# Attention stage: score matmuls issued two steps ahead in halves, with ring jobs assigned to steps by cost

A Trainium2 kernel in raw Bass, reviewed for correctness before it was run.

## The reference

~~~python
import numpy as np
import jax
import jax.numpy as jnp
def _softmax(x, axis=-1):
    return jax.nn.softmax(x, axis=axis)
def _gelu(x):
    return jax.nn.gelu(x, approximate=True)
def _silu(x):
    return jax.nn.silu(x)
def _sigmoid(x):
    return jax.nn.sigmoid(x)
def _layernorm(x, axis=-1, eps=1e-05):
    m = jnp.mean(x, axis=axis, keepdims=True)
    v = jnp.var(x, axis=axis, keepdims=True)
    return (x - m) / jnp.sqrt(v + eps)
def _scatter_add(tgt, idx, src, axis=0):
    return tgt.at[idx].add(src)
def _segment_sum(src, seg, n):
    return jax.ops.segment_sum(src, seg, n)
kernel_name = 'mk_macaron_d1_jaxref_r8_a1b366'
def setup_inputs(seed: int=0):
    np.random.seed(seed)
    _w = jnp.asarray
    def _L0_attn_setup():
        import jax, jax.numpy as jnp
        import numpy as np
        import math
        B, L, D, H = (32, 64, 512, 32)
        HD = D // H
        key = jax.random.key(seed)
        ks = jax.random.split(key, 9)
        s = 1.0 / math.sqrt(D)
        return {'x': jax.random.normal(ks[0], (B, L, D), jnp.float32), 'Wq': jax.random.normal(ks[1], (D, D), jnp.float32) * s, 'bq': jax.random.normal(ks[2], (D,), jnp.float32) * s, 'Wk': jax.random.normal(ks[3], (D, D), jnp.float32) * s, 'bk': jax.random.normal(ks[4], (D,), jnp.float32) * s, 'Wv': jax.random.normal(ks[5], (D, D), jnp.float32) * s, 'bv': jax.random.normal(ks[6], (D,), jnp.float32) * s, 'Wo': jax.random.normal(ks[7], (D, D), jnp.float32) * s, 'bo': jax.random.normal(ks[8], (D,), jnp.float32) * s}
    _L0_attn_in = _L0_attn_setup()
    def _L0_ffn_setup():
        import jax, jax.numpy as jnp
        import numpy as np
        B, T, D_IN, D_OUT = (8, 256, 512, 512)
        N_LORAS, RANK = (16, 32)
        SCALING = 1.0
        key = jax.random.key(seed)
        ks = jax.random.split(key, 8)
        std = 1.0 / D_IN ** 0.5
        x = jax.random.normal(ks[0], (B, T, D_IN), dtype=jnp.float32)
        idx = jax.random.randint(ks[1], (B,), 0, N_LORAS)
        gate = jax.nn.one_hot(idx, N_LORAS, dtype=jnp.float32)
        kernel = jax.random.normal(ks[2], (D_IN, D_OUT), dtype=jnp.float32) * std
        bias = jnp.zeros((D_OUT,), dtype=jnp.float32)
        lora_A = jax.random.normal(ks[3], (N_LORAS, RANK, D_IN), dtype=jnp.float32) * std
        lora_B = jax.random.normal(ks[4], (N_LORAS, D_OUT, RANK), dtype=jnp.float32) * 0.01
        lora_A_shared = jax.random.normal(ks[5], (RANK, D_IN), dtype=jnp.float32) * std
        lora_B_shared = jax.random.normal(ks[6], (D_OUT, RANK), dtype=jnp.float32) * 0.01
        return {'x': x, 'gate': gate, 'kernel': kernel, 'bias': bias, 'lora_A': lora_A, 'lora_B': lora_B, 'lora_A_shared': lora_A_shared, 'lora_B_shared': lora_B_shared}
    _L0_ffn_in = _L0_ffn_setup()
    _d = {'L0_attn_x': _L0_attn_in['x'], 'L0_attn_Wq': _L0_attn_in['Wq'], 'L0_attn_bq': _L0_attn_in['bq'], 'L0_attn_Wk': _L0_attn_in['Wk'], 'L0_attn_bk': _L0_attn_in['bk'], 'L0_attn_Wv': _L0_attn_in['Wv'], 'L0_attn_bv': _L0_attn_in['bv'], 'L0_attn_Wo': _L0_attn_in['Wo'], 'L0_attn_bo': _L0_attn_in['bo'], 'L0_ffn_gate': _L0_ffn_in['gate'], 'L0_ffn_kernel': _L0_ffn_in['kernel'], 'L0_ffn_bias': _L0_ffn_in['bias'], 'L0_ffn_lora_A': _L0_ffn_in['lora_A'], 'L0_ffn_lora_B': _L0_ffn_in['lora_B'], 'L0_ffn_lora_A_shared': _L0_ffn_in['lora_A_shared'], 'L0_ffn_lora_B_shared': _L0_ffn_in['lora_B_shared']}
    _x0 = _d['L0_attn_x']
    _d['L0_attn_x'] = jax.random.normal(jax.random.fold_in(jax.random.key(seed), 1), (2, 1024, 512), dtype=_x0.dtype)
    del _x0
    return _d
def reference(L0_attn_x, L0_attn_Wq, L0_attn_bq, L0_attn_Wk, L0_attn_bk, L0_attn_Wv, L0_attn_bv, L0_attn_Wo, L0_attn_bo, L0_ffn_gate, L0_ffn_kernel, L0_ffn_bias, L0_ffn_lora_A, L0_ffn_lora_B, L0_ffn_lora_A_shared, L0_ffn_lora_B_shared):
    def _L0_attn_ref(x, Wq, bq, Wk, bk, Wv, bv, Wo, bo):
        import jax, jax.numpy as jnp
        import numpy as np
        import math
        B, L, D, H = (32, 64, 512, 32)
        HD = D // H
        b, l, d = x.shape
        h, hd = (H, HD)
        q = (x @ Wq.T + bq).reshape(b, l, h, hd).transpose(0, 2, 1, 3)
        k = (x @ Wk.T + bk).reshape(b, l, h, hd).transpose(0, 2, 1, 3)
        v = (x @ Wv.T + bv).reshape(b, l, h, hd).transpose(0, 2, 1, 3)
        scores = jnp.einsum('bhqd,bhkd->bhqk', q, k) / math.sqrt(hd)
        causal = jnp.tril(jnp.ones((l, l), bool))
        scores = jnp.where(causal, scores, -jnp.inf)
        att = jax.nn.softmax(scores, axis=-1)
        out = jnp.einsum('bhqk,bhkd->bhqd', att, v)
        out = out.transpose(0, 2, 1, 3).reshape(b, l, d)
        return out @ Wo.T + bo
    def _L0_ffn_ref(x, gate, kernel, bias, lora_A, lora_B, lora_A_shared, lora_B_shared):
        import jax, jax.numpy as jnp
        import numpy as np
        B, T, D_IN, D_OUT = (8, 256, 512, 512)
        N_LORAS, RANK = (16, 32)
        SCALING = 1.0
        base_out = jnp.matmul(x, kernel) + bias
        b = gate.shape[0]
        x_flat = x.reshape(b, -1, x.shape[-1])
        A_eff = jnp.einsum('bn,nri->bri', gate, lora_A)
        B_eff = jnp.einsum('bn,nor->bor', gate, lora_B)
        Ax = jnp.einsum('bri,bti->btr', A_eff, x_flat)
        delta_flat = jnp.einsum('bor,btr->bto', B_eff, Ax)
        Ax_s = jnp.einsum('ri,bti->btr', lora_A_shared, x_flat)
        delta_flat = delta_flat + jnp.einsum('or,btr->bto', lora_B_shared, Ax_s)
        delta = delta_flat.reshape(x.shape[:-1] + (kernel.shape[-1],))
        return base_out + (SCALING * delta).astype(base_out.dtype)
    x = L0_attn_x
    x = x + 0.5 * _L0_ffn_ref(_layernorm(x, axis=-1), L0_ffn_gate, L0_ffn_kernel, L0_ffn_bias, L0_ffn_lora_A, L0_ffn_lora_B, L0_ffn_lora_A_shared, L0_ffn_lora_B_shared)
    x = x + _L0_attn_ref(_layernorm(x, axis=-1), L0_attn_Wq, L0_attn_bq, L0_attn_Wk, L0_attn_bk, L0_attn_Wv, L0_attn_bv, L0_attn_Wo, L0_attn_bo)
    x = x + 0.5 * _L0_ffn_ref(_layernorm(x, axis=-1), L0_ffn_gate, L0_ffn_kernel, L0_ffn_bias, L0_ffn_lora_A, L0_ffn_lora_B, L0_ffn_lora_A_shared, L0_ffn_lora_B_shared)
    return x
_drawn_inputs = setup_inputs
def setup_inputs(seed=0):
    import zlib
    import numpy as np
    out = dict(_drawn_inputs(seed))
    spreads = {'L0_ffn_bias': (0.0, 0.1)}
    factors = {'L0_attn_bq': 8.0, 'L0_attn_bk': 8.0}
    for name, (base, spread) in spreads.items():
        noise = np.random.default_rng([zlib.crc32(name.encode()), seed]).standard_normal(out[name].shape)
        drawn = base * np.exp(spread * noise) if base else spread * noise
        out[name] = jnp.asarray(drawn.astype(out[name].dtype))
    for name, factor in factors.items():
        out[name] = (out[name] * factor).astype(out[name].dtype)
    return out
~~~

## The kernel before

This version passed the check below.

Parts that the change does not touch are left out, as marked.

~~~python
from contextlib import ExitStack
import concourse.bass as bass
from concourse import mybir
F32 = mybir.dt.float32
F32R = mybir.dt.float32r
BF16 = mybir.dt.bfloat16
ALU = mybir.AluOpType
ACT = mybir.ActivationFunctionType
AX = mybir.AxisListType
P = 128
D = 512
NI = D // P
HD = 16
HEADS = D // HD
TOK = 2048
SEQ = 1024
BATCH = TOK // SEQ
CH = 512
CT = CH // P
NCH = TOK // CH
GROUPS = 8
GT = TOK // GROUPS // P
GC = GROUPS // NCH
LORAS = 16
RANK = 32
LCH = LORAS * RANK // P
EPS = 1e-5
FMIN = -3.0e38
HG = 4
NG = HEADS // HG
UNITS = BATCH * NG
VC = HD + 1
PARTS = 3
TERMS = [(0, 0), (0, 1), (0, 2), (1, 0), (1, 1), (2, 0)]
KROWS = HD * len(TERMS)
SROWS = KROWS + 2
NPACK = 3
LOADS = 3 * len(TERMS) + 1
QT = SEQ // P
STEPS = [(c, kt) for c in range(2) for kt in range(CT * (c + 1))]
NS = len(STEPS)
DIAG = [s for s, (c, kt) in enumerate(STEPS) if kt >= CT * c]
PBUF = 3
class Events:
    def __init__(self, sem, step=1, ahead=0):
        self.sem, self.step, self.ahead = sem, step, ahead
    def __getitem__(self, n):
        return self.sem, (n + (self.ahead + 1)) * self.step
def give_ahead(eng, events):
    for e in events:
        if e.ahead:
            eng.sem_inc(e.sem, e.ahead * e.step)
def project(pe, psum, left, right, done):
    terms = [(0, 1), (1, 0), (0, 0)]
    for n, (a, b) in enumerate(terms):
        for ic in range(NI):
            last = pe.matmul(psum, left(a, ic), right(b, ic), start=(n == 0 and ic == 0),
                             stop=(n == len(terms) - 1 and ic == NI - 1))
    last.then_inc(done, 1)
def build(nc, x, wqT, wkT, wvT, woT, bq, bk, bv, bo, gate, ffn_w, ffn_b, lora_a, lora_b, lora_as, lora_bs, out):
    with ExitStack() as whole:
        def dram(name, shape, dt):
            return nc.dram_tensor(name, shape, dt, kind="Internal").ap()
# ... lines 64 to 69 left out
        ident = whole.enter_context(nc.sbuf_tensor("ident", [P, P], F32))
        causal = whole.enter_context(nc.sbuf_tensor("causal", [P, CH], F32))
        ps = whole.enter_context(nc.psum_tensor("ps", [P, 8, 512], F32))
        small = whole.enter_context(nc.sbuf_tensor("small", [P, 8], F32))
# ... lines 74 to 79 left out
def stage_0(nc, ps, ident, causal, neg_half, eps, gate, lora_a, lora_b, lora_scr):
    with ExitStack() as ctx:
        def sb(name, shape, dt=F32):
            return ctx.enter_context(nc.sbuf_tensor(name, shape, dt))
        def sem(name):
            return ctx.enter_context(nc.semaphore(name))
# ... lines 86 to 93 left out
        HALF = GROUPS // 2
        block = ctx.enter_context(nc.Block())
        @block.sync
        def _(sp):
            sp.dma_start(gate_rows[:, :, :], gate.rearrange("(c p) b -> p c b", p=P)).then_inc(gate_in, 16)
            sp.dma_start(ab[:, 0, :, :], lora_a.rearrange("(c p) d -> p c d", p=P)).then_inc(a_in, 16)
            sp.dma_start(ab[:, 1, :, :], lora_b.rearrange("(c p) d -> p c d", p=P)).then_inc(b_in, 16)
            for half in range(2):
                for f in range(2):
                    sp.wait_ge(eff_taken, 2 * half + f + 1)
                    dst = lora_scr[half * HALF:(half + 1) * HALF, :, f * D:(f + 1) * D]
                    sp.dma_start(dst.rearrange("b r d -> (b r) d"), eff[:, half, f, :]).then_inc(eff_out, 16)
            sp.wait_ge(eff_out, 16 * 4)
        @block.gpsimd
        def _(pool):
# ... lines 109 to 114 left out
            pool.affine_select(out=ident[:, :], in_=ident[:, :], compare_op=ALU.not_equal, fill=1.0, base=0,
                               pattern=[[-1, P]], channel_multiplier=1).then_inc(consts, 1)
            pool.affine_select(out=causal[:, CH - P:CH], in_=causal[:, CH - P:CH], compare_op=ALU.is_ge,
                               fill=FMIN, base=0, pattern=[[-1, P]], channel_multiplier=1).then_inc(consts, 1)
            for n in range(P // RANK):
# ... lines 120 to 123 left out
        def _(dve):
            dve.wait_ge(zeroed, 3 + P // RANK)
            dve.wait_ge(gate_in, 16)
            for c in range(LCH):
                dve.tensor_tensor(spread[:, c, :, :],
                                  delta[:, :].unsqueeze(1).to_broadcast([P, GROUPS, RANK]),
                                  gate_rows[:, c, :].unsqueeze(2).to_broadcast([P, GROUPS, RANK]),
                                  ALU.mult).then_inc(spread_ok, 1)
            for half in range(2):
                for f in range(2):
                    n = 2 * half + f
                    dve.wait_ge(eff_made, n + 1)
                    dve.tensor_copy(eff[:, half, f, :], ps[:, n, :]).then_inc(eff_taken, 1)
        @block.tensor
        def _(pe):
            pe.wait_ge(spread_ok, LCH)
            for half in range(2):
                for f, arrived in enumerate((a_in, b_in)):
                    pe.wait_ge(arrived, 16)
                    for c in range(LCH):
                        g = spread[:, c, half * HALF:(half + 1) * HALF, :].rearrange("p b r -> p (b r)")
                        last = pe.matmul(ps[:, 2 * half + f, :], g, ab[:, f, c, :], start=(c == 0),
                                         stop=(c == LCH - 1))
                    last.then_inc(eff_made, 1)
def stage_a(nc, ps, ident, neg_half, eps, x, wqT, wkT, wvT, bq, bk, bv, bo, ffn_w, ffn_b, lora_as, lora_bs,
            lora_scr, x1_scr, q_scr, k_scr, v_scr):
    with ExitStack() as ctx:
        every = []
        def sb(name, shape, dt=F32):
            return ctx.enter_context(nc.sbuf_tensor("a_" + name, shape, dt))
        def events(name, step=1, ahead=0):
            every.append(Events(ctx.enter_context(nc.semaphore("a_" + name)), step, ahead))
            return every[-1]
        w_qkv = [[sb(f"w_{n}{h}", [P, NI, D], F32R) for h in range(2)] for n in "qkv"]
        w_ffn = sb("w_ffn", [P, NI, D])
# ... lines 159 to 164 left out
        x_n = sb("x_n", [P, CT, D])
        x_t = [sb(f"x_t{h}", [P, NI, CH], F32R) for h in range(2)]
        x1 = sb("x1", [P, CT, D])
        x1_b = sb("x1_b", [P, 2, D])
        stats, moments = sb("stats", [P, 2, CT, 6]), sb("moments", [P, 2, CT, 2])
        var_eps, rstd = sb("var_eps", [P, 2, CT]), sb("rstd", [P, 2, CT])
        qk = sb("qk", [P, 2, CH])
        rest = sb("rest", [P, 2, CH])
        parts = sb("parts", [P, 2, PARTS, CH], BF16)
        v_tile = sb("v_tile", [P, 2, HEADS, VC])
        biases = sb("biases", [P, 3, D])
# ... lines 176 to 198 left out
        def _(sp):
# ... lines 200 to 213 left out
            def chunk(i, last):
                row, half = i // 2, i % 2
                if not last:
                    sp.wait_ge(*norm_ok[0][i * CT + CT - 1])
                    sp.wait_ge(*xb_made[i * CT + CT - 1])
# ... lines 219 to 227 left out
                for t in range(CT):
                    sp.wait_ge(*v_taken[i * CT + t])
                    dst = v_scr[bass.ds(row * NG, NG), bass.ds(half * CH + t * P, P), :].rearrange("g p v -> p g v")
                    src = v_tile[:, t % 2, :, :].rearrange("p (g h) v -> p g (h v)", g=NG)
                    sp.dma_start(dst, src).then_inc(v_out[t % 2].sem, 16)
                for j in range(2 * NI):
                    scr = (q_scr, k_scr)[j // NI]
                    sp.wait_ge(*qk_cut[i * 2 * NI + j])
                    dst = scr[:, bass.ds(row * D + (j % NI) * P, P), bass.ds(half * CH, CH)].rearrange("s p n -> p s n")
                    sp.dma_start(dst, parts[:, j % 2, :, :]).then_inc(parts_out[j % 2].sem, 16)
            with sp.Fori(0, NCH - 1) as i:
                chunk(i, False)
            chunk(NCH - 1, True)
            for n in range(2):
                sp.wait_ge(*x1_out[n][NCH * CT // 2 - 1])
# ... lines 243 to 245 left out
        def _(pool):
# ... lines 247 to 266 left out
            def chunk(i, last):
# ... lines 268 to 271 left out
                store_x1(i, CT - 1)
                if not last:
                    for t in range(CT):
                        rstd_of(0, i + 1, t)
# ... lines 276 to 280 left out
            with pool.Fori(0, NCH - 1) as i:
                chunk(i, False)
            chunk(NCH - 1, True)
        @block.scalar
        def _(act):
# ... lines 286 to 321 left out
        def _(dve):
# ... lines 323 to 357 left out
            def chunk(i, last):
# ... lines 359 to 377 left out
                v_sum(i, CT - 1)
                if not last:
                    dve.wait_ge(*x_loaded[i + 1])
                for j in range(2 * NI):
# ... lines 382 to 384 left out
                    if j:
                        third_part(i, j - 1)
                    if not last and j < CT:
                        norm(0, i + 1, j, x_in[:, j, :])
                    if not last and 2 <= j < CT + 2:
                        norm_out(0, i + 1, j - 2, x_in[:, j - 2, :])
                third_part(i, 2 * NI - 1)
# ... lines 392 to 402 left out
            with dve.Fori(0, NCH - 1) as i:
                chunk(i, False)
            chunk(NCH - 1, True)
        @block.tensor
        def _(pe):
            pe.wait_ge(*shared_in[0])
            pe.wait_ge(*w_cut[2])
            def turn(i, n):
                ln, t = n // CT, n % CT
                pe.wait_ge(*norm_ok[ln][i * CT + t])
                pe.wait_ge(*t_cut[i * 2 * CT + n - 2])
                for ic in range(NI):
                    mm = pe.transpose(ps[:, 2 + n % 2, ic * P:(ic + 1) * P], x_n[:, t, ic * P:(ic + 1) * P], ident[:, :])
                mm.then_inc(turned.sem, 1)
            def rows(t):
                return lambda h, ic: x_t[h][:, ic, t * P:(t + 1) * P]
            def ffn(i, t):
                pe.wait_ge(*t_cut[i * 2 * CT + t])
                pe.wait_ge(*eff_cut[i * GC * NI + (t // GT + 1) * NI - 1])
                pe.wait_ge(*qk_taken[i * 2 * NI - CT + t])
                project(pe, ps[:, 4 + t, :], rows(t), lambda h, ic: w_eff[t // GT][h][:, ic, :], ffn_made.sem)
            def v_rows(i, t):
                pe.wait_ge(*t_cut[i * 2 * CT + CT + t])
                pe.wait_ge(*ffn_taken[i * CT + t])
                project(pe, ps[:, 4 + t, :], rows(t), lambda h, ic: w_qkv[2][h][:, ic, :], v_made.sem)
            def chunk(i):
                for g in range(GC):
                    pe.wait_ge(*factors_in[g][i])
                    for ic in range(NI):
                        n = g * NI + ic
                        pe.wait_ge(*sum_made[i * GC * NI + n - 2])
                        pe.matmul(ps[:, n % 2, :], factors[g][:, ic * P:(ic + 1) * P], factors[g][:, D:2 * D],
                                  start=True, stop=True).then_inc(eff_made.sem, 1)
                for t in range(CT):
                    turn(i, t)
                for t in range(CT):
                    ffn(i, t)
                    if t >= 2:
                        turn(i, CT + t - 2)
                v_rows(i, 0)
                turn(i, 2 * CT - 2)
                v_rows(i, 1)
                v_rows(i, 2)
                turn(i, 2 * CT - 1)
                v_rows(i, 3)
                for j in range(2 * NI):
                    at = j % NI * P
                    if j < CT:
                        pe.wait_ge(*v_taken[i * CT + j])
                    else:
                        pe.wait_ge(*qk_taken[i * 2 * NI + j - CT])
                    project(pe, ps[:, 4 + j % 4, :], lambda h, ic: w_qkv[j // NI][h][:, ic, at:at + P],
                            lambda h, ic: x_t[h][:, ic, :], qk_made.sem)
            with pe.Fori(0, NCH) as i:
                chunk(i)
def score_jobs():
    first = [("max", 0, h, q, 0, (q + 1) * P) for q in range(CT) for h in range(HG)]
    second = []
    for q in range(CT):
        for h in range(HG):
            second += [("max", 1, h, q, 0, CH), ("max", 1, h, q, CH, (q + 1) * P)]
    return first, second
def stage_b(nc, ps, ident, causal, q_scr, k_scr, v_scr, o_scr):
    with ExitStack() as ctx:
        every = []
        def sb(name, shape, dt=F32):
            return ctx.enter_context(nc.sbuf_tensor("b_" + name, shape, dt))
        def events(name, step=1, ahead=0):
            every.append(Events(ctx.enter_context(nc.semaphore("b_" + name)), step, ahead))
            return every[-1]
        S_BANK, O_BANK, RING, NRING = 0, 4, 5, 3
        q_pack = [sb(f"q_pack{n}", [SROWS, 2, HG, CH], BF16) for n in range(NPACK)]
        k_pack = [sb(f"k_pack{n}", [SROWS, HG, SEQ], BF16) for n in range(NPACK)]
        v_pack = [sb(f"v_pack{n}", [P, QT, HG * VC]) for n in range(NPACK)]
        probs = sb("probs", [P, PBUF, HG, CH])
        top = sb("top", [P, 4, HG * CT])
        neg_top = sb("neg_top", [HG * CT, 2, 2, P], BF16)
        o_t = sb("o_t", [P, 2, CH])
        inv = sb("inv", [P, 2, HG * CT])
        o_rows = sb("o_rows", [P, 2, HG * CT, HD])
        first, second = score_jobs()
        HOLD = 3
        ring = [("turn", 1)] + first + [("out", 0), ("turn", 0)] + second + [("out", 1)]
        J = len(ring)
        ring_start = first + [("turn", 0)] + second
        J0 = len(ring_start)
        EMPTY = (20, 36)
        slot = [n + sum(n >= e for e in EMPTY) for n in range(J)]
        SLOTS = J + len(EMPTY)
        SHIFT = -J0 % NRING
        assert SLOTS % NRING == 0
        def bank(n):
            return RING + slot[n] % NRING
        def earlier(n):
            s = slot[n]
            while True:
                s -= NRING
                if s < 0:
                    return slot.index(s + SLOTS) - J
                if s in slot:
                    return slot.index(s)
        def ring_of(more):
            return ring if more else [("turn", 1), ("out", 0), ("out", 1)]
        loaded = [events(f"loaded{n}", 16 * LOADS) for n in range(NPACK)]
        ones_ok = events("ones_ok", NPACK * 2 + 1)
        ring_made, ring_taken = events("ring_made"), events("ring_taken", ahead=NRING)
        top_ok, neg_hi = events("top_ok"), events("neg_hi")
        neg_in = [events(f"neg_in{c}", 32, 1) for c in range(2)]
        s_made, s_taken = events("s_made"), events("s_taken", ahead=2)
        masked = events("masked")
        pv_made = events("pv_made", ahead=PBUF)
        o_taken = events("o_taken", ahead=1)
        inv_ok = events("inv_ok")
        o_out = [events(f"o_out{c}", 16, 1) for c in range(2)]
        waited = events("waited")
        block = ctx.enter_context(nc.Block())
        TRIPLES = (UNITS - 2) // NPACK
        def over_units(eng, unit):
            with eng.Fori(0, TRIPLES) as i:
                for r in range(NPACK):
                    unit(i * NPACK + r, r, i, True, True)
            for u in range(TRIPLES * NPACK, UNITS):
                unit(u, u % NPACK, u // NPACK, u + 1 < UNITS, u + 2 < UNITS)
        @block.sync
        def _(sp):
            def load(u, r):
                rows = HG * HD
                for n, (q_part, k_part) in enumerate(TERMS):
                    at = slice(n * HD, (n + 1) * HD)
                    for c in range(2):
                        src = q_scr[q_part, bass.ds(u * rows, rows), c * CH:(c + 1) * CH].rearrange("(h d) n -> d h n", h=HG)
                        sp.dma_start(q_pack[r][at, c, :, :], src).then_inc(loaded[r].sem, 16)
                    src = k_scr[k_part, bass.ds(u * rows, rows), :].rearrange("(h d) n -> d h n", h=HG)
                    sp.dma_start(k_pack[r][at, :, :], src).then_inc(loaded[r].sem, 16)
                src = v_scr[bass.ds(u, 1), :, :].rearrange("a (t p) v -> p (a t) v", p=P)
                sp.dma_start(v_pack[r][:, :, :], src).then_inc(loaded[r].sem, 16)
            def neg_rows(u, r, c, taken):
                sp.wait_ge(*taken)
                for part in range(2):
                    sp.dma_start(q_pack[r][KROWS + part:KROWS + part + 1, c, :, :].rearrange("a h n -> a (h n)"),
                                 neg_top[:, c, part, :]).then_inc(neg_in[c].sem, 16)
            def store(u, c, taken):
                sp.wait_ge(*taken)
                dst = o_scr[bass.ds(u, 1), c * CH:(c + 1) * CH, :].rearrange("a (t p) v -> p (a t) v", p=P)
                sp.dma_start(dst, o_rows[:, c, :, :].rearrange("p (t h) d -> p t (h d)", t=CT)).then_inc(o_out[c].sem, 16)
            def unit(u, r, i, more, more2):
                neg_rows(u, r, 1, ring_taken[u * J + (J0 + ring.index(("turn", 1)))])
                if more2:
                    sp.wait_ge(*pv_made[u * NS - 1])
                    load(u + 2, (r + 2) % NPACK)
                outs = [n for n, job in enumerate(ring_of(more)) if job[0] == "out"]
                store(u, 0, ring_taken[u * J + (J0 + outs[0])])
                if more:
                    neg_rows(u + 1, (r + 1) % NPACK, 0, ring_taken[u * J + (J0 + ring.index(("turn", 0)))])
                store(u, 1, ring_taken[u * J + (J0 + outs[1])])
            load(0, 0)
            load(1, 1)
            neg_rows(0, 0, 0, ring_taken[len(first)])
            over_units(sp, unit)
            for c in range(2):
                sp.wait_ge(*o_out[c][UNITS - 1])
        @block.gpsimd
        def _(pool):
            give_ahead(pool, every)
            for n in range(NPACK):
                pool.memset(k_pack[n][KROWS:SROWS, :, :], 1.0).then_inc(ones_ok.sem, 1)
            def unit(u, r, i, more, more2):
                for s in DIAG:
                    pool.wait_ge(*s_taken[u * 2 * NS + 2 * s + 1])
                    pool.sem_inc(waited.sem, 1)
                    block_ = probs[:, s % PBUF, :, 0:P]
                    pool.affine_select(out=block_, in_=block_, compare_op=ALU.is_ge, fill=0.0, base=0,
                                       pattern=[[0, HG], [1, P]], channel_multiplier=-1).then_inc(masked.sem, 1)
            with pool.Fori(0, UNITS) as u:
                unit(u, None, None, None, None)
        @block.scalar
        def _(act):
            def exps(u, s):
                c, kt = STEPS[s]
                width = CH - max(0, kt - CT * c) * P
                act.wait_ge(*pv_made[u * NS + s - PBUF])
                for half in range(2):
                    act.wait_ge(*s_made[u * 2 * NS + 2 * s + half])
                    act.activation(probs[:, s % PBUF, 2 * half:2 * half + 2, 0:width],
                                   ps[:, S_BANK + 2 * half:S_BANK + 2 * half + 2, 0:width], ACT.Exp).then_inc(s_taken.sem, 1)
            def take_out(u, c):
                last = [n for n, (cc, _) in enumerate(STEPS) if cc == c][-1]
                act.wait_ge(*pv_made[u * NS + last])
                act.activation(o_t[:, c, :], ps[:, O_BANK, :], ACT.Copy).then_inc(o_taken.sem, 1)
            def unit(u):
                for s in range(NS):
                    exps(u, s)
                    if s == CT + 1:
                        take_out(u, 0)
                take_out(u, 1)
            act.wait_ge(*ones_ok[0])
            with act.Fori(0, UNITS) as u:
                unit(u)
        @block.vector
        def _(dve):
            dve.memset(ps[:, O_BANK, :], 0.0).then_inc(ones_ok.sem, 1)
            for n in range(NPACK):
                dve.memset(q_pack[n][KROWS:SROWS, :, :, :], 0.0).then_inc(ones_ok.sem, 1)
            def job(what, n, n_bank, u):
                dve.wait_ge(*ring_made[n])
                if what[0] == "max":
                    _, c, h, q, a, w = what
                    at = h * CT + q
                    if a == 0 and w == CH and c == 1:
                        dve.tensor_reduce(top[:, 1, at:at + 1], ps[:, n_bank, :], AX.X, ALU.max).then_inc(ring_taken.sem, 1)
                    else:
                        dve.sem_inc(waited.sem, 1)
                        dve.tensor_tensor_reduce(ps[:, n_bank, 0:w], ps[:, n_bank, 0:w], causal[:, CH - w:CH], 1.0, FMIN,
                                                 ALU.add, ALU.max, top[:, 2 * c, at:at + 1]).then_inc(ring_taken.sem, 1)
                elif what[0] == "turn":
                    c = what[1]
                    dve.wait_ge(*neg_in[c][(u + (1 - c)) - 1])
                    dve.tensor_scalar(neg_top[:, c, 0, :], ps[0:HG * CT, n_bank, 0:P], -1.0, None,
                                      ALU.mult).then_inc(neg_hi.sem, 1)
                    dve.wait_ge(*neg_hi[u * 2 + (2 - c)])
                    dve.scalar_tensor_tensor(out=neg_top[:, c, 1, :], in0=ps[0:HG * CT, n_bank, 0:P], scalar=-1.0,
                                             in1=neg_top[:, c, 0, :], op0=ALU.mult,
                                             op1=ALU.subtract).then_inc(ring_taken.sem, 1)
                else:
                    c = what[1]
                    banks = ps[:, n_bank, :].rearrange("p (n v) -> p n v", v=32)
                    dve.reciprocal(inv[:, c, :].unsqueeze(2), banks[:, :, HD:VC]).then_inc(inv_ok.sem, 1)
                    dve.wait_ge(*inv_ok[u * 2 + c])
                    dve.wait_ge(*o_out[c][u - 1])
                    dve.tensor_tensor(o_rows[:, c, :, :], banks[:, :, 0:HD],
                                      inv[:, c, :].unsqueeze(2).to_broadcast([P, HG * CT, HD]),
                                      ALU.mult).then_inc(ring_taken.sem, 1)
            def join_top(u, n):
                dve.wait_ge(*ring_taken[n])
                dve.tensor_tensor(top[:, 3, :], top[:, 1, :], top[:, 2, :], ALU.max).then_inc(top_ok.sem, 1)
            for n, what in enumerate(ring_start):
                job(what, n, RING + (n + SHIFT) % NRING, -1)
            join_top(0, J0 - 1)
            def unit(u, r, i, more, more2):
                for n, what in enumerate(ring_of(more)):
                    job(what, u * J + (J0 + n), bank(n), u)
                    if what == second[-1]:
                        join_top(u + 1, u * J + (J0 + n))
            with dve.Fori(0, UNITS - 1) as u:
                unit(u, None, None, True, True)
            unit(UNITS - 1, None, None, False, False)
        @block.tensor
        def _(pe):
            def job(what, n, n_bank, free, r, u, half0):
                pe.wait_ge(*ring_taken[free])
                if what[0] == "max":
                    _, c, h, q, a, w = what
                    mm = pe.matmul(ps[:, n_bank, 0:w], q_pack[r][0:KROWS, c, h, q * P:(q + 1) * P], k_pack[r][0:KROWS, h, a:a + w],
                                   start=True, stop=True)
                elif what[0] == "turn":
                    c = what[1]
                    if c == 0:
                        pe.wait_ge(*ring_taken[half0])
                    else:
                        pe.wait_ge(*top_ok[u])
                    mm = pe.transpose(ps[0:HG * CT, n_bank, 0:P], top[:, 3 * c, :], ident[:, :])
                else:
                    c = what[1]
                    pe.wait_ge(*o_taken[u * 2 + c])
                    for q in range(CT):
                        mm = pe.transpose(ps[:, n_bank, q * P:(q + 1) * P], o_t[:, c, q * P:(q + 1) * P], ident[:, :])
                mm.then_inc(ring_made.sem, 1)
            def scores(u, r, s):
                c, kt = STEPS[s]
                skip = max(0, kt - CT * c) * P
                if s == 0 or STEPS[s - 1][0] != c:
                    pe.wait_ge(*neg_in[c][u])
                for half in range(2):
                    pe.wait_ge(*s_taken[u * 2 * NS + 2 * s + half - 2])
                    for h in range(2 * half, 2 * half + 2):
                        mm = pe.matmul(ps[:, S_BANK + h, 0:CH - skip], k_pack[r][:, h, kt * P:(kt + 1) * P],
                                       q_pack[r][:, c, h, skip:CH], start=True, stop=True)
                    mm.then_inc(s_made.sem, 1)
            def values(u, r, s):
                c, kt = STEPS[s]
                skip = max(0, kt - CT * c) * P
                if s in DIAG:
                    pe.wait_ge(*masked[u * len(DIAG) + DIAG.index(s)])
                else:
                    pe.wait_ge(*s_taken[u * 2 * NS + 2 * s + 1])
                if kt == 0:
                    pe.wait_ge(*o_taken[u * 2 + c - 1])
                for h in range(HG):
                    mm = pe.matmul(ps[32 * h:32 * h + VC, O_BANK, skip:CH], v_pack[r][:, kt, h * VC:(h + 1) * VC],
                                   probs[:, s % PBUF, h, 0:CH - skip], start=(kt == 0),
                                   stop=(kt == CT * (c + 1) - 1))
                mm.then_inc(pv_made.sem, 1)
            pe.wait_ge(*ones_ok[0])
            pe.wait_ge(*loaded[0][0])
            for n, what in enumerate(ring_start):
                job(what, n, RING + (n + SHIFT) % NRING, n - NRING, 0, -1, len(first) - 1)
            scores(0, 0, 0)
            def width(s):
                c, kt = STEPS[s]
                return CH - max(0, kt - CT * c) * P
            def goal(s, n_jobs, more):
                out0 = ring_of(more).index(("out", 0))
                if not more:
                    return 1 if s < CT + 2 else 2
                share = sum(map(width, range(s + 1))) / sum(map(width, range(NS)))
                want = max(1, int((n_jobs - HOLD - 1) * share))
                return min(want, out0) if s < CT + 2 else max(want, out0 + 1)
            def unit(u, r, i, more, more2):
                jobs = ring_of(more)
                if more:
                    nr, ni = (r + 1) % NPACK, i + (r + 1) // NPACK
                    pe.wait_ge(*loaded[nr][ni])
                n = 0
                for s in range(NS + 1):
                    if s + 1 < NS:
                        scores(u, r, s + 1)
                    elif s + 1 == NS and more:
                        scores(u + 1, (r + 1) % NPACK, 0)
                    upto = goal(s, len(jobs), more) if s < NS else len(jobs)
                    while n < upto:
                        job(jobs[n], u * J + (J0 + n), bank(n), u * J + (J0 + earlier(n)), (r + 1) % NPACK, u,
                            u * J + (J0 + len(first)))
                        n += 1
                    if s < NS:
                        values(u, r, s)
            over_units(pe, unit)
def stage_c(nc, ps, ident, neg_half, eps, woT, ffn_w, ffn_b, lora_as, lora_bs, lora_scr, x1_scr, o_scr, out):
    with ExitStack() as ctx:
        every = []
        def sb(name, shape, dt=F32):
            return ctx.enter_context(nc.sbuf_tensor("c_" + name, shape, dt))
        def events(name, step=1, ahead=0):
            every.append(Events(ctx.enter_context(nc.semaphore("c_" + name)), step, ahead))
            return every[-1]
        w_out = [sb(f"w_out{h}", [P, NI, D], F32R) for h in range(2)]
        w_ffn = sb("w_ffn", [P, NI, D])
        w_in = sb("w_in", [P, NI, D])
        factors = [sb(f"factors{g}", [2 * RANK, 2 * D]) for g in range(GC)]
        w_sum = sb("w_sum", [P, 2, D])
        w_eff = [[sb(f"w_eff{g}{h}", [P, NI, D], F32R) for h in range(2)] for g in range(GC)]
        o_in = sb("o_in", [P, CT, D])
        x1_in = sb("x1_in", [P, CT, D])
        x2 = sb("x2", [P, CT, D])
        x2_b = sb("x2_b", [P, CT, D])
        x_n = sb("x_n", [P, CT, D])
        x_t = [[sb(f"x_t{n}{h}", [P, NI, CH], F32R) for h in range(2)] for n in range(2)]
        y = sb("y", [P, 2, D])
        bias = sb("bias", [P, D])
        stats, moments = sb("stats", [P, CT, 6]), sb("moments", [P, CT, 2])
        var_eps, rstd = sb("var_eps", [P, CT]), sb("rstd", [P, CT])
        w_loaded, w_hi, w_cut = events("w_loaded", 16), events("w_hi"), events("w_cut")
        params_in, shared_in = events("params_in", 16 * 2), events("shared_in", 16 * 2 * GC)
        factors_in = [events(f"factors_in{g}", 16) for g in range(GC)]
        bias_ok = events("bias_ok")
        o_loaded, x1_loaded = events("o_loaded", 16 * CT), events("x1_loaded", 16)
        eff_made, sum_made = events("eff_made"), events("sum_made", ahead=2)
        eff_hi, eff_cut = events("eff_hi"), events("eff_cut", ahead=2)
        st_ok, mom_ok, var_ok, rstd_ok, norm_ok = [events(s) for s in ("st_ok", "mom_ok", "var_ok", "rstd_ok", "norm_ok")]
        turned, t_hi, t_cut = events("turned"), events("t_hi"), events("t_cut", ahead=2)
        proj_made, proj_taken = events("proj_made", ahead=1), events("proj_taken")
        x2b_made = events("x2b_made")
        ffn_made, ffn_taken = events("ffn_made", ahead=1), events("ffn_taken", ahead=CT)
        y_out = [events(f"y_out{n}", 16, 1) for n in range(2)]
        waited = events("waited")
        block = ctx.enter_context(nc.Block())
        x1_view = x1_scr.rearrange("(t p) d -> p t d", p=P)
        out_view = out.rearrange("(t p) d -> p t d", p=P)
        @block.sync
        def _(sp):
            def load(i, row, half):
                for t in range(CT):
                    src = o_scr[bass.ds(row * NG, NG), bass.ds(half * CH + t * P, P), :].rearrange("g p v -> p g v")
                    sp.dma_start(o_in[:, t, :].rearrange("p (g v) -> p g v", g=NG), src).then_inc(o_loaded.sem, 16)
            load(0, 0, 0)
            sp.dma_start(w_in[:, :, :], woT.rearrange("(c p) d -> p c d", p=P)).then_inc(w_loaded.sem, 16)
            sp.dma_start(x1_in[:, :, :], x1_view[:, 0:CT, :]).then_inc(x1_loaded.sem, 16)
            for g in range(GC):
                sp.dma_start(factors[g][RANK:2 * RANK, 0:D], lora_as).then_inc(shared_in.sem, 16)
                sp.dma_start(factors[g][RANK:2 * RANK, D:2 * D], lora_bs).then_inc(shared_in.sem, 16)
                sp.dma_start(factors[g][0:RANK, :], lora_scr[g, :, :]).then_inc(factors_in[g].sem, 16)
            sp.dma_start(w_ffn[:, :, :], ffn_w.rearrange("(c p) d -> p c d", p=P)).then_inc(params_in.sem, 16)
            sp.dma_start(bias[:, :], ffn_b).then_inc(params_in.sem, 16)
            def chunk(i, last):
                if not last:
                    sp.wait_ge(*eff_made[i * GC * NI + GC * NI - 1])
                    for g in range(GC):
# ... lines 789 to 797 left out
            with sp.Fori(0, NCH - 1) as i:
                chunk(i, False)
            chunk(NCH - 1, True)
            for n in range(2):
                sp.wait_ge(*y_out[n][NCH * CT // 2 - 1])
# ... lines 803 to 883 left out
        def _(pe):
            pe.wait_ge(*shared_in[0])
            def turn(i, n, source):
                pe.wait_ge(*t_cut[i * 2 * CT + n - 2])
                t = n % CT
                for ic in range(NI):
                    mm = pe.transpose(ps[:, 2 + n % 2, ic * P:(ic + 1) * P], source[:, t, ic * P:(ic + 1) * P], ident[:, :])
                mm.then_inc(turned.sem, 1)
            def ffn(i, t):
                pe.wait_ge(*t_cut[i * 2 * CT + CT + t])
# ... lines 894 to 897 left out
            with pe.Fori(0, NCH) as i:
                for g in range(GC):
                    pe.wait_ge(*factors_in[g][i])
                    for ic in range(NI):
                        n = g * NI + ic
                        pe.wait_ge(*sum_made[i * GC * NI + n - 2])
                        pe.matmul(ps[:, n % 2, :], factors[g][:, ic * P:(ic + 1) * P], factors[g][:, D:2 * D],
                                  start=True, stop=True).then_inc(eff_made.sem, 1)
                pe.wait_ge(*o_loaded[i])
                for t in range(CT):
                    turn(i, t, o_in)
                pe.wait_ge(*w_cut[0])
                for t in range(CT):
# ... lines 911 to 914 left out
                    if t >= 2:
                        pe.wait_ge(*norm_ok[i * CT + t - 2])
                        turn(i, CT + t - 2, x_n)
                ffn(i, 0)
                pe.wait_ge(*norm_ok[i * CT + 2])
                turn(i, CT + 2, x_n)
                ffn(i, 1)
                pe.wait_ge(*norm_ok[i * CT + 3])
                turn(i, CT + 3, x_n)
                ffn(i, 2)
                ffn(i, 3)
def kernel(L0_attn_x, L0_attn_Wq, L0_attn_bq, L0_attn_Wk, L0_attn_bk, L0_attn_Wv, L0_attn_bv, L0_attn_Wo,
# ... lines 927 to 931 left out
    def rows(v):
        return np.broadcast_to(np.asarray(v)[None, :], (P, D))
    shape = np.asarray(L0_attn_x).shape
    arrays = {
# ... lines 936 to 954 left out
    args = [nc.dram_tensor(n, a.shape, mybir.dt.from_np(a.dtype), kind="ExternalInput").ap()
            for n, a in arrays.items()]
    out = nc.dram_tensor("out", (TOK, D), F32, kind="ExternalOutput").ap()
    build(nc, *args, out)
    r = run_bass_kernel_spmd(nc, [arrays], core_ids=[0])
    return r.results[0]["out"].reshape(shape)
~~~

## The change

The change keeps the tensor engine further ahead of the exponentials. Scores for a step are issued two steps before the matching value matmuls, split by half so that each pair of banks is refilled as soon as its exponential has read it. The ring jobs that find the next unit's row maxima, together with the transpose `("turn", 0)`, are now spread over the steps by estimated cost. They are interleaved in thirds between the two score halves and the value matmuls.

~~~diff
--- before.py
+++ after.py
@@ -470,8 +470,9 @@
         def events(name, step=1, ahead=0):
             every.append(Events(ctx.enter_context(nc.semaphore("b_" + name)), step, ahead))
             return every[-1]
         S_BANK, O_BANK, RING, NRING = 0, 4, 5, 3
+        AHEAD = 2
         q_pack = [sb(f"q_pack{n}", [SROWS, 2, HG, CH], BF16) for n in range(NPACK)]
         k_pack = [sb(f"k_pack{n}", [SROWS, HG, SEQ], BF16) for n in range(NPACK)]
         v_pack = [sb(f"v_pack{n}", [P, QT, HG * VC]) for n in range(NPACK)]
         probs = sb("probs", [P, PBUF, HG, CH])
@@ -479,14 +480,35 @@
         neg_top = sb("neg_top", [HG * CT, 2, 2, P], BF16)
         o_t = sb("o_t", [P, 2, CH])
         inv = sb("inv", [P, 2, HG * CT])
         o_rows = sb("o_rows", [P, 2, HG * CT, HD])
+        def width(s):
+            c, kt = STEPS[s]
+            return CH - max(0, kt - CT * c) * P
         first, second = score_jobs()
-        HOLD = 3
-        ring = [("turn", 1)] + first + [("out", 0), ("turn", 0)] + second + [("out", 1)]
-        J = len(ring)
         ring_start = first + [("turn", 0)] + second
         J0 = len(ring_start)
+        def jobs_by_step():
+            todo = first + [("turn", 0)] + second
+            cost = [75 + (job[5] if job[0] == "max" else P) for job in todo]
+            all_cost, all_width = sum(cost), sum(map(width, range(NS)))
+            by_step, given = [], 0.0
+            for s in range(NS):
+                now = [("turn", 1)] if s == 0 else []
+                goal = all_cost * sum(map(width, range(s + 1))) / all_width
+                while todo and given + cost[0] / 2 <= goal:
+                    now.append(todo.pop(0))
+                    given += cost.pop(0)
+                if s == CT + OUT_LAG:
+                    now.append(("out", 0))
+                by_step.append(now)
+            return by_step[:-1] + [by_step[-1] + todo + [("out", 1)]]
+        OUT_LAG = 0
+        by_step = jobs_by_step()
+        ring = sum(by_step, [])
+        J = len(ring)
+        tail = [[("turn", 1)] if s == 0 else [("out", 0)] if s == CT + OUT_LAG else [("out", 1)] if s == NS - 1 else []
+                for s in range(NS)]
         EMPTY = (20, 36)
         slot = [n + sum(n >= e for e in EMPTY) for n in range(J)]
         SLOTS = J + len(EMPTY)
         SHIFT = -J0 % NRING
@@ -501,9 +523,9 @@
                     return slot.index(s + SLOTS) - J
                 if s in slot:
                     return slot.index(s)
         def ring_of(more):
-            return ring if more else [("turn", 1), ("out", 0), ("out", 1)]
+            return ring if more else sum(tail, [])
         loaded = [events(f"loaded{n}", 16 * LOADS) for n in range(NPACK)]
         ones_ok = events("ones_ok", NPACK * 2 + 1)
         ring_made, ring_taken = events("ring_made"), events("ring_taken", ahead=NRING)
         top_ok, neg_hi = events("top_ok"), events("neg_hi")
@@ -591,9 +613,9 @@
                 act.activation(o_t[:, c, :], ps[:, O_BANK, :], ACT.Copy).then_inc(o_taken.sem, 1)
             def unit(u):
                 for s in range(NS):
                     exps(u, s)
-                    if s == CT + 1:
+                    if s == CT - 1 + AHEAD:
                         take_out(u, 0)
                 take_out(u, 1)
             act.wait_ge(*ones_ok[0])
             with act.Fori(0, UNITS) as u:
@@ -666,19 +688,18 @@
                     pe.wait_ge(*o_taken[u * 2 + c])
                     for q in range(CT):
                         mm = pe.transpose(ps[:, n_bank, q * P:(q + 1) * P], o_t[:, c, q * P:(q + 1) * P], ident[:, :])
                 mm.then_inc(ring_made.sem, 1)
-            def scores(u, r, s):
+            def scores(u, r, s, half):
                 c, kt = STEPS[s]
                 skip = max(0, kt - CT * c) * P
-                if s == 0 or STEPS[s - 1][0] != c:
+                if half == 0 and (s == 0 or STEPS[s - 1][0] != c):
                     pe.wait_ge(*neg_in[c][u])
-                for half in range(2):
-                    pe.wait_ge(*s_taken[u * 2 * NS + 2 * s + half - 2])
-                    for h in range(2 * half, 2 * half + 2):
-                        mm = pe.matmul(ps[:, S_BANK + h, 0:CH - skip], k_pack[r][:, h, kt * P:(kt + 1) * P],
-                                       q_pack[r][:, c, h, skip:CH], start=True, stop=True)
-                    mm.then_inc(s_made.sem, 1)
+                pe.wait_ge(*s_taken[u * 2 * NS + 2 * s + half - 2])
+                for h in range(2 * half, 2 * half + 2):
+                    mm = pe.matmul(ps[:, S_BANK + h, 0:CH - skip], k_pack[r][:, h, kt * P:(kt + 1) * P],
+                                   q_pack[r][:, c, h, skip:CH], start=True, stop=True)
+                mm.then_inc(s_made.sem, 1)
             def values(u, r, s):
                 c, kt = STEPS[s]
                 skip = max(0, kt - CT * c) * P
                 if s in DIAG:
@@ -695,37 +716,29 @@
             pe.wait_ge(*ones_ok[0])
             pe.wait_ge(*loaded[0][0])
             for n, what in enumerate(ring_start):
                 job(what, n, RING + (n + SHIFT) % NRING, n - NRING, 0, -1, len(first) - 1)
-            scores(0, 0, 0)
-            def width(s):
-                c, kt = STEPS[s]
-                return CH - max(0, kt - CT * c) * P
-            def goal(s, n_jobs, more):
-                out0 = ring_of(more).index(("out", 0))
-                if not more:
-                    return 1 if s < CT + 2 else 2
-                share = sum(map(width, range(s + 1))) / sum(map(width, range(NS)))
-                want = max(1, int((n_jobs - HOLD - 1) * share))
-                return min(want, out0) if s < CT + 2 else max(want, out0 + 1)
+            for s in range(AHEAD):
+                scores(0, 0, s, 0)
+                scores(0, 0, s, 1)
             def unit(u, r, i, more, more2):
-                jobs = ring_of(more)
                 if more:
                     nr, ni = (r + 1) % NPACK, i + (r + 1) // NPACK
                     pe.wait_ge(*loaded[nr][ni])
                 n = 0
-                for s in range(NS + 1):
-                    if s + 1 < NS:
-                        scores(u, r, s + 1)
-                    elif s + 1 == NS and more:
-                        scores(u + 1, (r + 1) % NPACK, 0)
-                    upto = goal(s, len(jobs), more) if s < NS else len(jobs)
-                    while n < upto:
-                        job(jobs[n], u * J + (J0 + n), bank(n), u * J + (J0 + earlier(n)), (r + 1) % NPACK, u,
-                            u * J + (J0 + len(first)))
-                        n += 1
-                    if s < NS:
-                        values(u, r, s)
+                for s in range(NS):
+                    jobs = (by_step if more else tail)[s]
+                    for place in range(3):
+                        if place != 1 and s + AHEAD < NS:
+                            scores(u, r, s + AHEAD, place // 2)
+                        elif place != 1 and more:
+                            scores(u + 1, (r + 1) % NPACK, s + AHEAD - NS, place // 2)
+                        elif place == 1:
+                            values(u, r, s)
+                        for what in jobs[len(jobs) * place // 3:len(jobs) * (place + 1) // 3]:
+                            job(what, u * J + (J0 + n), bank(n), u * J + (J0 + earlier(n)), (r + 1) % NPACK, u,
+                                u * J + (J0 + len(first)))
+                            n += 1
             over_units(pe, unit)
 def stage_c(nc, ps, ident, neg_half, eps, woT, ffn_w, ffn_b, lora_as, lora_bs, lora_scr, x1_scr, o_scr, out):
     with ExitStack() as ctx:
         every = []
~~~

## The check

The check is the build for the chip, then a run in the instruction-level simulator with its race detector on. The run must end, and the outputs must be finite and agree with the reference within bounds. The ways it can end:

A. it passes
B. a data race: two accesses to the same memory (SBUF, PSUM or DRAM) that nothing orders, a PSUM bank conflict among them
C. a semaphore race: a wait that different increments can meet, or an increment or clear that is not ordered with a wait and can change what the wait sees
D. deadlock or hang: instructions wait on each other for ever, whether the build finds the cycle, the simulator stops, or the run times out
E. NaN or inf turns up in an output or on the way
F. wrong values: finite, but they differ from the reference by more than the check allows
G. a read of memory that was never written or still holds another tile's data, or an access out of bounds
H. the build refuses the kernel: no space, an operand or instruction that the hardware rules do not allow, or a check of the builder such as low-precision accumulation
I. the chip stops the program with an error

## The review, before the run

**Constants.** `NS` = 12, with steps 0–3 for c=0 and 4–11 for c=1. `PBUF` = 3 and `UNITS` = 16. The ring has J = 1+16+1+32+1+1 = 52 jobs. With two empty slots `SLOTS` = 54, so `assert SLOTS % NRING == 0` holds. J0 = 49.

**Ring order.** By step 3 the cost goal is about 6176, and all 16 `first` jobs are placed. Step 4 takes `("turn", 0)`, five `second` jobs and `("out", 0)`. So `turn 0` sits at ring index 17 and the last `first` job at 16. That matches the wait on `u * J + (J0 + len(first))`. DVE, SP and PE derive their indices from the same list, and `tail` flattens to the same three jobs as before. Safe.

**Score banks 0–3.** `scores(s, half)` waits `s_taken[u*24 + 2*s + half - 2]`, the exponential of the previous step on the same half. Each pair of banks is refilled only after ACT has read it. Safe against overwriting.

**`probs`.** `exps` waits `pv_made[u*NS + s - PBUF]`. `values` waits `masked` or `s_taken`. Unchanged and safe.

**`o_t`, `O_BANK`, middle of the unit.**
- `take_out(u, 0)` runs after `exps(u, 5)` and needs `values(3)`.
- In PE iteration 3, `scores(5, 0)` precedes `values(3)`, but it needs only `exp(4, 0)`, which comes before `take_out(u, 0)` on ACT.
- `values(4)` waits for `o_taken[2u]`, and everything that requires has already been issued. Safe.

**`neg_in`, packs.** `turn 1` is issued in iteration 0 and `scores(4, …)` in iteration 2. `out 0` and `turn 0` are issued in iteration 4, and the next unit's `scores(0)` in iteration 10. SP's order, store then `neg_rows`, closes no cycle. The load into pack (r+2)%3 still waits for unit u-1's last values. Safe.

**End of the unit: the place that deserves the least trust.** ACT ends each unit with an unconditional `take_out(u, 1)` before the next unit's exponentials. It waits `pv_made[u * NS + last]` with last = 11, which means `values(u, 11)`.

On PE, iteration s = 11 runs place 0 first. There `s + AHEAD` = 13, so with `more` set the branch `scores(u + 1, (r + 1) % NPACK, s + AHEAD - NS, place // 2)` issues step 1, half 0 of unit u+1. Its wait is `s_taken[(u+1)*24 + 2 + 0 - 2]` = `s_taken[(u+1)*24]`, the exponential of step 0, half 0 in unit u+1. Only after that, at place 1, does PE reach `values(u, 11)`.

Numbers for u = 0:
- PE waits for `s_taken` ≥ 24+3 = 27. The two given ahead plus unit 0's 24 exponentials make 26. The 27th must come from `exps(1, 0)`.
- ACT reaches `exps(1, 0)` only after `take_out(0, 1)`, which waits for `pv_made` ≥ 11+4 = 15. Three given ahead plus `values` 0–10 make 14. The 15th must come from `values(0, 11)`, which stands behind the blocked PE wait.

Both engines take their streams in order, so neither moves. DVE, Pool and SP then run dry on ring and mask events.

The old version avoided this. Its lookahead at s = 11 was `scores(u + 1, …, 0)`, which needs only the exponentials of unit u's step 11, and those precede `take_out(u, 1)`. The two-step lookahead crosses the `take_out`. The c=0 evacuation has the delay `CT - 1 + AHEAD`, but the c=1 evacuation has no matching delay into the next unit.

**Numerics, layouts, space.** The operands, widths and dtypes of the matmuls are the same and no buffer is added, so no build rule is newly touched. No unordered access was found before the stop in unit 0.

Chances: A 2%, B 1%, C 1%, D 94%, E 0%, F 1%, G 0%, H 1%, I 0%.

Forecast: D.

## The result

The version deadlocked.

~~~text
DeadlockException: Deadlock detected!
simulate(): machine quiescent with 10 timeline(s) still parked — deadlock:
  core 0 I-1900: parked on SemWait { wait: SyncWait { sync_type: semaphore, id: 165, ant_name: Some("b_s_taken"), wait_mode: sem_ge_reg, wait_value: None, wait_reg: Some("Pool_tmp_1897") }, receive_overhead_ns: 8 }
  core 0 I-2090: parked on SemWait { wait: SyncWait { sync_type: semaphore, id: 167, ant_name: Some("b_pv_made"), wait_mode: sem_ge_reg, wait_value: None, wait_reg: Some("Activation_tmp_2087") }, receive_overhead_ns: 8 }
  core 0 I-2091: parked on DeviceAcquire { device: Engine { engine: Activation, component: WAIT_STAGE }, role: OTHER, parts: DeviceParts { mask: 65535, mode: 0 } }
  core 0 I-2502: parked on SemWait { wait: SyncWait { sync_type: semaphore, id: 158, ant_name: Some("b_ring_made"), wait_mode: sem_ge_reg, wait_value: None, wait_reg: Some("DVE_tmp_2499") }, receive_overhead_ns: 11 }
  core 0 I-3078: parked on DeviceAcquire { device: Engine { engine: PE, component: WAIT_STAGE }, role: OTHER, parts: DeviceParts { mask: 65535, mode: 0 } }
  core 0 I-3078: parked on SemWait { wait: SyncWait { sync_type: semaphore, id: 165, ant_name: Some("b_s_taken"), wait_mode: sem_ge_reg, wait_value: None, wait_reg: Some("PE_tmp_3075") }, receive_overhead_ns: 29 }
  core 0 I-3079: parked on DeviceAcquire { device: Engine { engine: PE, component: WAIT_STAGE }, role: OTHER, parts: DeviceParts { mask: 65535, mode: 0 } }
  core 0 I-3081: parked on DeviceAcquire { device: Engine { engine: PE, component: WAIT_STAGE }, role: OTHER, parts: DeviceParts { mask: 65535, mode: 0 } }
  core 0 I-5629: parked on SemWait { wait: SyncWait { sync_type: semaphore, id: 159, ant_name: Some("b_ring_taken"), wait_mode: sem_ge_reg, wait_value: None, wait_reg: Some("SP_tmp_1616") }, receive_overhead_ns: 0 }
  Core 0: ACT waits for PE, PE waits for ACT.
  The program has branches, so an instruction said to be still to come may never run.
  Core 0: ACT is stuck at I-2090 (Activation, kernel.py:613): b_pv_made (Sem167) is 14 and must be >= 15. PE I-2697 (Matmult, kernel.py:712) adds 1 on each pass of its loop, and PE is stuck in that loop at I-3078; 83 more instructions would add to it.
  Core 0: PE is stuck at I-3078 (Matmult, kernel.py:699): b_s_taken (Sem165) is 26 and must be >= 27. ACT I-1959 (Activation, kernel.py:608) adds 1 on each pass of its loop, and ACT is stuck in that loop at I-2090; 23 more instructions would add to it.
[cut]
~~~

## The repair

A later version passed the same check. Against the failing version:

~~~diff
--- before.py
+++ after.py
@@ -605,27 +605,31 @@
                 act.wait_ge(*pv_made[u * NS + s - PBUF])
                 for half in range(2):
                     act.wait_ge(*s_made[u * 2 * NS + 2 * s + half])
                     act.activation(probs[:, s % PBUF, 2 * half:2 * half + 2, 0:width],
                                    ps[:, S_BANK + 2 * half:S_BANK + 2 * half + 2, 0:width], ACT.Exp).then_inc(s_taken.sem, 1)
             def take_out(u, c):
                 last = [n for n, (cc, _) in enumerate(STEPS) if cc == c][-1]
                 act.wait_ge(*pv_made[u * NS + last])
                 act.activation(o_t[:, c, :], ps[:, O_BANK, :], ACT.Copy).then_inc(o_taken.sem, 1)
-            def unit(u):
-                for s in range(NS):
+            def unit(u, more):
+                for s in range(1, NS):
                     exps(u, s)
-                    if s == CT - 1 + AHEAD:
+                    if s == CT:
                         take_out(u, 0)
+                if more:
+                    exps(u + 1, 0)
                 take_out(u, 1)
             act.wait_ge(*ones_ok[0])
-            with act.Fori(0, UNITS) as u:
-                unit(u)
+            exps(0, 0)
+            with act.Fori(0, UNITS - 1) as u:
+                unit(u, True)
+            unit(UNITS - 1, False)
         @block.vector
         def _(dve):
             dve.memset(ps[:, O_BANK, :], 0.0).then_inc(ones_ok.sem, 1)
             for n in range(NPACK):
                 dve.memset(q_pack[n][KROWS:SROWS, :, :, :], 0.0).then_inc(ones_ok.sem, 1)
             def job(what, n, n_bank, u):
                 dve.wait_ge(*ring_made[n])
                 if what[0] == "max":
                     _, c, h, q, a, w = what
~~~

## Why

**The cause.** The end of every unit but the last has two places whose orders contradict each other, one on ACT and one on PE.

On ACT, `unit(u)` ends with `take_out(u, 1)`. The exponentials of the next unit come only on the next trip of the loop. So `take_out(u, 1)` stands before `exps(u + 1, 0)` in ACT's stream.

On PE, iteration s = 11 runs place 0 before place 1. Place 0 takes the branch `scores(u + 1, (r + 1) % NPACK, s + AHEAD - NS, place // 2)`, which is step 1, half 0 of the next unit. Place 1 is `values(u, r, s)`. So `scores(u + 1, step 1, half 0)` stands before `values(u, 11)`.

Now the waits:
- The PE scores wait on `s_taken[u * 2 * NS + 2 * s + half - 2]`. For unit 1, step 1, half 0 that is index 24, so the value must be 24 + 3 = 27. The 27th increment comes from the first half of `exps(1, 0)`, which on ACT comes after `take_out(0, 1)`.
- `take_out(0, 1)` waits on `pv_made[u * NS + last]`, index 11, so the value must be 11 + 4 = 15. The 15th increment comes from `values(0, 11)`, which on PE comes after the blocked scores.

The counts agree with the tool. `s_taken` holds 2 given ahead plus 24 from unit 0, which is 26. `pv_made` holds 3 given ahead plus `values` 0–10, which is 14. The message reads "is 14 and must be >= 15" and "is 26 and must be >= 27", and it adds "ACT waits for PE, PE waits for ACT."

The other parked engines follow from this. DVE waits for ring jobs that PE has not issued. Pool has finished unit 0's masks and waits for an exponential of unit 1. SP must be at the store of `("out", 1)`, because PE could pass `neg_in` for unit 1 only after SP's previous step.

The version before looked one step ahead. Its lookahead at s = 11 was step 0 of the next unit, whose `s_taken` waits need only exponentials up to step 11. Those precede `take_out(u, 1)` on ACT.

**The repair.** These lines in `unit(u, more)` remove the cycle:

`if more:` / `exps(u + 1, 0)`, placed before `take_out(u, 1)`.

`exps(u + 1, 0)` needs `pv_made` of `values(u, 9)` and the scores of step 0, which PE issued in iterations 9 and 10. It can therefore run while PE waits at place 0 of iteration 11. PE then goes on to `values(u, 11)`, and `take_out(u, 1)` follows. The wait counts stay as they were; only ACT's order changes, so this is a cure.

`for s in range(1, NS)`, the leading `exps(0, 0)`, the loop to `UNITS - 1` and the peeled `unit(UNITS - 1, False)` belong to it. They keep each exponential issued once: 1 + 15 × 12 + 11 = 192, equal to 16 × 12.

`if s == CT:` moves the c=0 evacuation from after step 5 to after step 4. By count it plays no part in the cycle. In iteration 3 the latest exponential PE needs up to `values(u, 3)` is half 0 of `exps(u, 4)`, and that stands before `take_out(u, 0)` at either place.

**Not settled.** No run has the repair without the `s == CT` line. Issuing `values(u, r, s)` ahead of the lookahead scores at s = 11 should also break the cycle (not run).

## On a chip

The chip would hang too: the Trainium skill's architecture page has each engine run its own stream and meet the others only through semaphores, and its hang-debugging page lists an unsatisfiable set of semaphore waits as a cause of kernel hangs. PE's reorder window would not help, since the TensorE page lets it pull only weight loads ahead and keeps matmuls in program order. No chip run is shown.

## The review in hindsight

The review was right. The step that decided it was setting the last statement of ACT's `unit` beside place 0 of PE's iteration s = 11 and turning both waits into numbers, 27 against 26 and 15 against 14. The tool printed the same four values.

It also checked the same pattern in the middle of the unit and cleared it correctly, because there the exponential PE needs stands before `take_out(u, 0)`.

Two small points remain. It set the delay `CT - 1 + AHEAD` beside the missing one for c=1 without saying that this is the same 5 that `CT + 1` was, so that edited line changed nothing. One step of delay is enough, as the repair's `s == CT` shows. It also said Pool would run dry on "mask events"; Pool produces those, and it was parked on `b_s_taken`.

## What to carry to other kernels

When one engine is made to look further ahead, recompute every wait of the lookahead at the boundary between outer trips, not only inside one trip. For each such wait, find the producing instruction in the other engine's stream and list what stands before it there. If something before it waits for work that the first engine issues after its lookahead, the two deadlock. Writing both thresholds as numbers for the first trip, increments given ahead included, can show it before any run.
